# A change to a kernel

A Trainium2 kernel in raw Bass. Each change is traced through the code before it is run; then its result is given, and at the end why.

## The inputs

From the reference program:

~~~python
kernel_name = 'mk_cond_resid_d4_seqx_r4_20ee24'
~~~

The reference program's inputs, by name, type and shape:

~~~text
x: float32 [4, 512, 512]
cond_2048: float32 [4, 512]
L0_cond_W_emb: float32 [512, 1024]
L0_cond_b_emb: float32 [1024]
L0_cond_g_norm: float32 [512]
L0_cond_W_qkv: float32 [512, 1536]
L0_cond_g_q: float32 [32]
L0_cond_g_k: float32 [32]
L0_cond_W_out: float32 [512, 512]
L1_cond_W_ih: float32 [512, 1536]
L1_cond_W_hh: float32 [512, 1536]
L1_cond_b_ih: float32 [1536]
L1_cond_b_hh: float32 [1536]
L3_cond_b: float32 [512]
~~~

## The kernel

This version passes the check below. Parts that the changes do not touch are left out, as marked.

~~~python
import math
import concourse.bass as bass
from concourse import mybir
from contextlib import ExitStack
F32 = mybir.dt.float32
BF16 = mybir.dt.bfloat16
ALU = mybir.AluOpType
ACT = mybir.ActivationFunctionType
AX = mybir.AxisListType
B, T, D, HEADS = 4, 512, 512, 16
P = 128
C = D // P
NG = 4
DH = D // HEADS
TAPS = B
PAD = TAPS - 1
TP = T + PAD
TB = T // P
NI = C * B
EPS = 1e-6
NS = C * B
R_COND, R_GN, R_B3, R_BES, R_BEH, R_BN, R_GQ, R_GK, NR = 0, 4, 5, 6, 7, 8, 9, 10, 11
def build(nc, x, vec, w_emb, w_qk, w_v, w_out, w_rz, w_n, w_hh, b_rz, out):
    with ExitStack() as ctx:
        def sb(name, shape, dt=F32):
            return ctx.enter_context(nc.sbuf_tensor(name, shape, dt))
        def sem(name):
            return ctx.enter_context(nc.semaphore(name))
        ps = ctx.enter_context(nc.psum_tensor("ps", [P, 8 * 512], F32))
        bank = [ps[:, 512 * i:512 * i + 512] for i in range(8)]
        whh = sb("whh", [P, C, 3 * D])
        seq = sb("seq", [P, NI, TP])
        vecT = sb("vecT", [P, C, NR])
        ident = sb("ident", [P, P])
        arena = sb("arena", [P, 36608])
        def at(first, n):
            return arena[:, first:first + n]
        used = [0]
        def take(n):
            used[0] += n
            return at(used[0] - n, n)
        w_all = take(C * 3 * D)
        wqk = w_all[:, 0:8 * D].rearrange("p (c s k n) -> p c s k n", c=C, s=2, k=C)
        wv = w_all[:, 8 * D:12 * D].rearrange("p (k n) -> p k n", k=C)
        wout = take(C * D).rearrange("p (k n) -> p k n", k=C)
# ... lines 46 to 55 left out
        NPT = 3
# ... lines 57 to 59 left out
        oT = take(2 * C * T).rearrange("p (a c t) -> p a c t", a=2, c=C)
# ... lines 61 to 75 left out
        seq_cb = seq[:].rearrange("p (c b) t -> p c b t", c=C)
        s_apart = sem("s_apart")
        s_whh, s_wih, s_brz = sem("s_whh"), sem("s_wih"), sem("s_brz")
        PQ, PK, SS, OB = 4, 5, 6, 7
        l_vec, l_emb, l_v, l_out = sem("l_vec"), sem("l_emb"), sem("l_v"), sem("l_out")
        l_x = [sem(f"l_x{b}") for b in range(B)]
        l_qk = [sem(f"l_qk{c}") for c in range(C)]
        d_const, g_const = sem("d_const"), sem("g_const")
        p_emb, d_turn, d_mod, d_wout = sem("p_emb"), sem("d_turn"), sem("d_mod"), sem("d_wout")
        a_xsq, p_xs, a_rx, d_xn, g_xn = sem("a_xsq"), sem("p_xs"), sem("a_rx"), sem("d_xn"), sem("g_xn")
        p_proj, a_raw, a_sq = [[sem(f"{n}_{s}") for s in "qk"] for n in ("p_proj", "a_raw", "a_sq")]
        p_norm, a_ln, a_rn, d_n = [[sem(f"{n}_{s}") for s in "qk"] for n in ("p_norm", "a_ln", "a_rn", "d_n")]
        p_v, a_v, p_out, d_out = sem("p_v"), sem("a_v"), sem("p_out"), sem("d_out")
        p_s, d_max, d_top, p_top, a_top = sem("p_s"), sem("d_max"), sem("d_top"), sem("p_top"), sem("a_top")
# ... lines 90 to 95 stand in the diff
            return n >= 4 and n % 4 < 2
        def v_of(n, i):
            return n // 4 + 1, 2 * (n % 2) + i
        def out_of(n, i):
            return n // 4 - 1, 2 * (n % 2) + i
        def has_x(n):
            return n in (1, 5, 9)
        with nc.Block() as block:
            @block.sync
            def _(e):
                e.dma_start(vecT[:].rearrange("p c r -> p (c r)"), vec).then_inc(l_vec, 16)
                e.dma_start(seq_cb[:, :, 0, PAD:TP], x[:, :, 0, :]).then_inc(l_x[0], 16)
                for c in range(2):
                    e.dma_start(wqk[:, c].rearrange("p s k n -> p (s k n)"), w_qk[:, c, :]).then_inc(l_qk[c], 16)
                e.dma_start(wv.rearrange("p k n -> p (k n)"), w_v).then_inc(l_v, 16)
                for c in range(2, C):
                    e.dma_start(wqk[:, c].rearrange("p s k n -> p (s k n)"), w_qk[:, c, :]).then_inc(l_qk[c], 16)
                e.dma_start(seq_cb[:, :, 1, PAD:TP], x[:, :, 1, :]).then_inc(l_x[1], 16)
                e.dma_start(wout.rearrange("p k n -> p (k n)"), w_out).then_inc(l_out, 16)
# ... lines 115 to 127 stand in the diff
                    e.wait_ge(sem_, n)
                    e.sem_inc(s_apart, 1)
                def add_shift(b):
                    for c in range(C):
                        wait(d_xn, C * b + c + 1)
                        e.tensor_scalar(xnT[:, c], xnT[:, c], modT[:, 1, c, b:b + 1], 0.0, ALU.add, ALU.add
                                        ).then_inc(g_xn, 1)
                def add_first(n):
                    wait(a_exp, 8 * n + 4)
                    if n:
                        wait(p_sum, n)
                    e.tensor_tensor(acc, pT[:, (4 * n) % NPT], pT[:, (4 * n + 1) % NPT], ALU.add).then_inc(g_acc, 1)
                def add_third(n):
                    wait(g_acc, 2 * n + 1)
                    wait(a_exp, 8 * n + 6)
                    e.tensor_tensor(acc, acc, pT[:, (4 * n + 2) % NPT], ALU.add).then_inc(g_acc, 1)
                e.memset(ident[:], 0.0).then_inc(g_const, 1)
                wait(g_const, 1)
                e.affine_select(out=ident[:], in_=ident[:], compare_op=ALU.not_equal, fill=1.0, base=0,
                                pattern=[[-1, P]], channel_multiplier=1).then_inc(g_const, 1)
                e.memset(seq[:, :, 0:PAD], 0.0).then_inc(g_const, 1)
                add_shift(0)
                for n in range(NS):
                    add_first(n)
                    if has_x(n):
                        add_shift(n // 4 + 1)
                    add_third(n)
            @block.scalar
            def _(e):
                def squares_x(b):
# ... lines 158 to 160 left out
                    for c in range(C):
                        e.activation(xsq[:, c], seq_cb[:, c, b, PAD:TP], ACT.Square).then_inc(a_xsq, 1)
                def rms_x(b):
# ... lines 164 to 166 left out
                    e.activation(rxb, bank[SS], ACT.Ln, bias=eps[:], scale=1.0 / D).then_inc(a_rx, 1)
                    e.wait_ge(a_rx, 2 * b + 1)
                    e.activation(rxb, rxb, ACT.Exp, scale=-0.5).then_inc(a_rx, 1)
                def keep(s, n):
                    e.wait_ge(p_proj[s], n + 1)
                    if n:
                        e.wait_ge(d_n[s], n)
                    e.activation(raw[:, s], bank[PQ + s], ACT.Copy).then_inc(a_raw[s], 1)
                    if n:
                        e.wait_ge(p_norm[s], n)
                    e.activation(sqb[:, s], bank[PQ + s], ACT.Square).then_inc(a_sq[s], 1)
                def rms(s, n):
                    e.wait_ge(p_norm[s], n + 1)
                    e.activation(rnb[:, s], bank[SS], ACT.Ln, bias=eps[:], scale=1.0 / DH).then_inc(a_ln[s], 1)
# ... lines 181 to 191 left out
                def exponentials(n, j):
                    i = 4 * n + j
                    if i >= NPT:
                        e.wait_ge(p_pv, i - NPT + 1)
# ... lines 196 to 200 left out
                    for h in range(2):
                        e.wait_ge(p_st, 2 * i + h + 1)
                        e.activation(pT[:, i % NPT, 2 * h:2 * h + 2].rearrange("p g t -> p (g t)"),
                                     ps[:, 1024 * h:1024 * h + 1024], ACT.Exp).then_inc(a_exp, 1)
                def invert(n):
                    e.wait_ge(p_sum, n + 1)
                    if n:
                        e.wait_ge(d_o, n)
                    e.activation(rsum, bank[SS], ACT.Ln).then_inc(a_lsum, 1)
# ... lines 210 to 228 left out
                for n in range(NS):
# ... lines 230 to 237 left out
                    if n + 2 < NS:
# ... lines 239 to 242 left out
                    if n + 2 < NS:
                        keep(1, n + 2)
                        rms(0, n + 2)
                    exponentials(n, 2)
                    if n + 2 < NS:
                        rms(1, n + 2)
                    if has_v(n):
# ... lines 250 to 255 stand in the diff
                    e.wait_ge(a_rx, 2 * b + 2)
                    if b:
                        for s in range(2):
                            e.wait_ge(p_proj[s], C * b)
                        e.wait_ge(p_v, TB * b)
                    for c in range(C):
                        e.scalar_tensor_tensor(xnT[:, c], seq_cb[:, c, b, PAD:TP], modT[:, 0, c, b:b + 1], rxb,
                                               ALU.mult, ALU.mult).then_inc(d_xn, 1)
                def norm(s, n):
                    g = (gqs[:], vecT[:, 0, R_GK:R_GK + 1])[s]
# ... lines 266 to 268 left out
                    e.scalar_tensor_tensor((qT, kT)[s][:, n % 3], raw[:, s], g, rnb[:, s], ALU.mult, ALU.mult
                                           ).then_inc(d_n[s], 1)
# ... lines 271 to 286 left out
                def heads_out(n):
                    b, c = divmod(n, C)
                    e.wait_ge(a_rsum, n + 1)
                    if b >= 2:
                        e.wait_ge(p_out, C * (b - 1))
                    e.tensor_tensor(oT[:, b % 2, c], bank[OB], rsum, ALU.mult).then_inc(d_o, 1)
                def add_out(n, i):
                    b, c = out_of(n, i)
# ... lines 295 to 300 stand in the diff
                e.memset(ones_h[:], 1.0).then_inc(k, 1)
                e.memset(bank[PQ][:, 0:256], 0.0).then_inc(k, 1)
                e.memset(onesb[:], 0.0).then_inc(k, 1)
                e.memset(top_h[:], 0.0).then_inc(k, 1)
                e.wait_ge(k, 6)
                for g in range(NG):
                    q = slice(32 * g, 32 * g + 32)
# ... lines 308 to 311 left out
                e.tensor_scalar(gqs[:], vecT[:, 0, R_GQ:R_GQ + 1], float(DH) ** -0.5, None, ALU.mult).then_inc(k, 1)
                e.wait_ge(p_emb, 1)
                e.transpose(sT[:], bank[PQ][:, 0:256].rearrange("p (q c i) -> p q c i", q=2, c=C)).then_inc(d_turn, 1)
# ... lines 315 to 319 left out
                e.scalar_tensor_tensor(modT[:, 0], modT[:, 0], 1.0, vecT[:, :, R_GN:R_GN + 1].broadcast_to([P, C, B]),
                                       ALU.add, ALU.mult).then_inc(d_mod, 1)
# ... lines 322 to 333 left out
                for c in range(C):
                    d = wout[:, c, P * c:P * c + P]
                    e.tensor_tensor(d, d, ident[:], ALU.add).then_inc(d_wout, 1)
                for s in range(2):
                    for c in range(C):
                        e.tensor_copy(tap[:, :, B * c:B * c + B, s], vecT[:, c, 0:TAPS].rearrange("p (k a) -> p k a", a=1)
                                      .broadcast_to([P, TAPS, B]))
                        e.tensor_copy(b3x[:, B * c:B * c + B, s], vecT[:, c, R_B3:R_B3 + 1].broadcast_to([P, B]))
                for n in range(NS):
                    if n + 1 < NS:
                        maxima(n + 1, 0)
                    if has_out(n - 1):
                        add_out(n - 1, 1)
                    if n:
# ... lines 348 to 358 stand in the diff
                    if n + 2 < NS:
# ... lines 360 to 369 stand in the diff
                    for g in range(NG):
                        rows = slice(32 * g, 32 * g + 32)
                        last = e.matmul(dst[rows], w[:, rows], v, start=start, stop=stop)
                    return last
                def sums_x(b):
# ... lines 375 to 378 left out
                    for k in range(C):
                        e.wait_ge(a_xsq, C * b + k + 1)
                        product(bank[SS], ones[:], xsq[:, k], k == 0, k == C - 1).then_inc(p_xs, 1)
                def project(s, n, chunks):
                    b, c = divmod(n, C)
                    for k in chunks:
# ... lines 385 to 390 left out
                        last = product(bank[PQ + s], wqk[:, c, s, k], xnT[:, k], k == 0, k == C - 1)
                        if k == C - 1:
                            last.then_inc(p_proj[s], 1)
                def free(e, m, i, n):
                    if m >= -2 and has_v(m):
                        b, t = v_of(m, i)
                        e.wait_ge(a_v, TB * b + t + 1)
                    elif has_out(m):
                        b, c = out_of(m, i)
                        e.wait_ge(d_out, C * b + c + 1)
                    elif n >= 1:
                        e.wait_ge(a_sq[i], n)
                def norm(s, n):
# ... lines 404 to 416 left out
                    product(bank[SS], onesb[:], sqb[:, s], True, True).then_inc(p_norm[s], 1)
                def value_tile(n, i, chunks):
                    b, t = v_of(n, i)
                    for k in chunks:
# ... lines 421 to 424 left out
                        last = product(bank[PQ + i], xnT[:, k, P * t:P * t + P], wv[:, k], k == 0, k == C - 1)
                        if k == C - 1:
                            last.then_inc(p_v, 1)
                def out_tile(n, i, chunks):
                    b, c = out_of(n, i)
                    for k in chunks:
                        if k == 0:
                            if b == 0 and c == 0:
                                e.wait_ge(d_wout, C)
                            if c == 0:
                                e.wait_ge(d_o, C * b + C)
                            if n + 2 < NS:
                                e.wait_ge(a_sq[i], n + 3)
                            else:
                                free(e, 13 if n == NS else n - 1, i, 0)
                        last = product(bank[PQ + i], wout[:, k, P * c:P * c + P], oT[:, b % 2, k], k == 0, k == C - 1)
                        if k == C - 1:
                            last.then_inc(p_out, 1)
                def tile_x(n, i, chunks):
                    if has_v(n):
                        value_tile(n, i, chunks)
                    elif has_out(n):
                        out_tile(n, i, chunks)
                def scores(n, j):
                    if j == 0:
                        for s in range(2):
                            e.wait_ge(d_n[s], n + 1)
                    if n > 1 or (n and j):
                        e.wait_ge(a_exp, 8 * (n - 1) + 2 * j)
                    elif n or j:
                        e.wait_ge(d_max, 8 * n + 2 * j)
                    for g in range(NG):
# ... lines 457 to 462 stand in the diff
                    else:
                        e.wait_ge(a_lsum, n - 1)
                    e.wait_ge(d_top, n + 1)
                    for t in range(TB):
                        last = product(bank[SS][:, P * t:P * t + P], top_h[:, t], ident_h[:], True, True)
                    last.then_inc(p_top, 1)
                def shifted(n, j):
                    if j == 0:
                        e.wait_ge(a_top, n + 1)
                    if n + 1 == NS:
                        e.wait_ge(a_exp, 8 * n + 2 * j)
                    for g in range(NG):
                        if g % 2 == 0 and n + 1 < NS:
                            e.wait_ge(d_max, 8 * (n + 1) + 2 * j + g // 2 + 1)
                        q = slice(32 * g, 32 * g + 32)
                        e.matmul(bank[g], kT[q, n % 3, P * j:P * j + P], qT[q, n % 3], start=True, stop=False)
                    for g in range(NG):
                        q = slice(32 * g, 32 * g + 32)
                        last = e.matmul(bank[g], ones_h[q, :], mT[q, :], start=False, stop=True)
                        if g % 2:
                            last.then_inc(p_st, 1)
                def weigh(n, j):
                    b, c = divmod(n, C)
                    i = 4 * n + j
                    if j == 0:
                        e.wait_ge(a_v, TB * b + TB)
                        if n:
                            e.wait_ge(d_o, n)
                    e.wait_ge(a_exp, 2 * i + 2)
                    for g in range(NG):
                        h = slice(P * c + 32 * g, P * c + 32 * g + 32)
                        last = e.matmul(bank[OB][32 * g:32 * g + 32], v_nat[:, b % 2, j, h], pT[:, i % NPT, g],
                                        start=j == 0, stop=j == TB - 1)
                    last.then_inc(p_pv, 1)
                def sums(n):
                    e.wait_ge(a_top, min(n + 2, NS))
                    e.wait_ge(g_acc, 2 * n + 2)
                    for last_block in range(2):
                        src = pT[:, (4 * n + 3) % NPT] if last_block else acc
                        for g in range(NG):
                            last = e.matmul(bank[SS][32 * g:32 * g + 32], ones[:, 0:32], src[:, g], start=not last_block,
                                            stop=bool(last_block))
                    last.then_inc(p_sum, 1)
# ... lines 506 to 508 left out
                for k in range(C):
                    for G in range(NG):
                        last = e.matmul(bank[PQ][32 * G:32 * G + B, 0:256], vecT[:, k, 0:B], wemb[:, k, :, G, :],
                                        start=k == 0, stop=k == C - 1)
                last.then_inc(p_emb, 1)
# ... lines 514 to 523 left out
                scores(0, 0)
                project(1, 1, range(C))
                scores(0, 1)
                norm(0, 1)
                value_tile(-1, 0, range(C))
                scores(0, 2)
                norm(1, 1)
# ... lines 531 to 537 stand in the diff
                    if n:
                        weigh(n - 1, 3)
                        sums(n - 1)
                    shifted(n, 0)
                    if ahead:
                        project(0, n + 2, range(0, 3))
                    if more:
                        scores(n + 1, 1)
                    if ahead:
                        project(0, n + 2, range(3, 4))
                    weigh(n, 0)
# ... lines 549 to 561 left out
                    shifted(n, 2)
# ... lines 563 to 565 left out
                    if more:
                        scores(n + 1, 3)
                    tile_x(n, 0, range(3, 4))
                    weigh(n, 2)
                    tile_x(n, 1, range(0, 1))
                    shifted(n, 3)
# ... lines 572 to 659 stand in the diff
                return v
            if len(shape) == 3:
                return v.rearrange("p (a b) -> p a b", a=shape[1])
            return v.rearrange("p (a b c) -> p a b c", a=shape[1], b=shape[2])
        NH = NI // 2
# ... lines 665 to 670 left out
        z_d0 = tile([P, 2, HS])
        zero = tile([P, P])
        prd = tile([P, 2, TAPS * NI * 2])
        blk = tile([P, 2, P])
# ... lines 675 to 681 stand in the diff
        N_CLEAR = 9
        TILE_BLOCKS = B * 2 * NG + C * B
        def h_of(u, h):
            return hb[:, u, h, 0:HS].rearrange("p (i s) -> p i s", s=3)[:, :, 2]
        POOL_OPS = 9
        s_store = sem("out_store")
        stores = [(P * i, P) for i in range(TB - 1)] + [(T - P, 64), (T - 64, 32), (T - 32, 32)]
# ... lines 689 to 700 stand in the diff
                def bring_moving(q, k):
                    tile_, i = q // TILE_BLOCKS + 1, q % TILE_BLOCKS
                    if i < B * 2 * NG:
                        j = i % (2 * NG)
                        src = wrz[:, k, P * j:P * j + P]
                    else:
                        src = seq[:, B * k + i % B, PAD + P * tile_:PAD + P * tile_ + P]
                    e.dma_start(moving[:, k, :], src).then_inc(s_moving[k], 16)
# ... lines 709 to 716 stand in the diff
                    bring_moving(0, k)
                first = 2 * HALF
                for tile_ in range(TB - 1):
                    for i in range(TILE_BLOCKS):
                        q = tile_ * TILE_BLOCKS + i
                        for k in range(C):
                            if q + 1 < (TB - 1) * TILE_BLOCKS:
                                e.wait_ge(st["s_part"], C * q + k + 1)
                                bring_moving(q + 1, k)
                        if i < B * 2 * NG:
                            b, j = divmod(i, 2 * NG)
                            e.wait_ge(st["s_taken"], q + 2)
                            e.dma_start(gi_d[b, P * (tile_ + 1):P * (tile_ + 2), j, :], blk[:, j % 2]).then_inc(s_kept[j % 2], 16)
# ... lines 730 to 744 left out
                e.wait_ge(st["s_seed_z"], 2 * T)
                e.sem_inc(s_ring[0], 16 * NG)
# ... lines 747 to 750 left out
            def _(e):
                def step(t, u):
                    half = (e.snap(2 * t + 1), e.snap(2 * t + 2))
                    h4 = e.snap(2 * t + 4)
                    now = e.snap(t + PAD)
                    def turn_rn(h):
                        e.wait_ge(st["s_rn"], half[h])
# ... lines 758 to 760 left out
                    def turn_z(h):
                        e.wait_ge(st["s_z"], half[h])
# ... lines 763 to 765 left out
                    def scan_n(h):
                        e.wait_ge(st["s_sig"], half[h])
                        e.tensor_tensor_scan(pre[:, h], r_d0[:, h], trn[:, h, 1, 0:2 * NH], 0.0,
                                             ALU.mult, ALU.add).then_inc(st["s_pre"], 1)
                    def scan_h(h):
                        e.wait_ge(st["s_tanh"], half[h])
# ... lines 772 to 783 left out
                    e.tensor_tensor(x_now, x_now,
                                    hb[:, 1 - u, :, 0:HS].rearrange("p h (b c s) -> p h c b s", c=2, s=3)[:, :, :, :, 2],
                                    ALU.add).then_inc(st["s_x3"], 1)
# ... lines 787 to 791 left out
                def take_n(c, b, first, count):
                    e.wait_ge(st["s_part"], e.snap(count * C))
                    e.tensor_scalar(gate_of(c)[:, bass.ds(b, 1), first:first + P],
                                    bank[FB][:, 0:P].rearrange("p (a t) -> p a t", a=1), vecT[:, c, R_BN:R_BN + 1], None,
                                    ALU.add).then_inc(st["s_taken"], 1)
# ... lines 797 to 803 left out
                for h in range(2):
                    e.tensor_copy(h_of(0, h).rearrange("p (b c) -> p b c", b=B),
                                  vecT[:, 2 * h:2 * h + 2, 0:B].rearrange("p c b -> p b c")).then_inc(c, 1)
# ... lines 807 to 809 left out
                for tile_ in range(TB):
                    first = P * tile_
                    if tile_ + 1 < TB:
                        done = TILE_BLOCKS * tile_
# ... lines 814 to 821 left out
                        for c in range(C):
                            with e.Fori(0, B) as b:
                                for v in range(2):
                                    step(b * 2 + (first + 64 + 8 * c + v), v)
                                take_n(c, b, first + P, e.snap(b + (done + 2 * NG * B + B * c + 1)))
                        first += 96
                    with e.Fori(0, (P * (tile_ + 1) - first) // 2) as it:
                        for v in range(2):
                            step(it * 2 + (first + v), v)
            @block.scalar
            def _(e):
                e.wait_ge(st["s_clear"], N_CLEAR)
                e.preload_act_table_set("sigmoid_and_others")
                n_in = trn[:, :, 1, 0:2 * NH].rearrange("p h (i s) -> p h i s", s=2)[:, :, :, 1]
                def bring(t):
# ... lines 837 to 843 stand in the diff
                e.wait_ge(st["s_open"], 1)
                e.wait_ge(s_ring[0], 16 * NG)
                for h in range(2):
                    seed_rn(h, 0)
# ... lines 848 to 850 left out
                with e.Fori(0, T // RING) as it:
                    for v in range(RING):
                        u = v % 2
                        t = it * RING + v
                        s = (v + 1) % RING
                        half = (e.snap(2 * t + 1), e.snap(2 * t + 2))
# ... lines 857 to 867 left out
                        def new(h):
                            e.wait_ge(st["s_pre"], half[h])
# ... lines 870 to 872 left out
                        if s % HALF == 0:
                            e.wait_ge(s_ring[s // HALF], (it + (1 if s else 2)) * (16 * NG))
# ... lines 875 to 886 left out
            def _(e):
                wv = whh[:].rearrange("p c (q G n) -> p c q G n", q=3, G=NG)
                def step(t, u):
                    half = (e.snap(2 * t + 1), e.snap(2 * t + 2))
                    def products(dst, gates, h, k2):
                        n = len(range(3)[gates]) * 64
                        for k in (2 * k2, 2 * k2 + 1):
                            hv = h_of(u, k // 2).rearrange("p (b c) -> p b c", c=2)[:, :, k % 2]
                            for G in range(NG):
                                last = e.matmul(bank[dst[h]][32 * G:32 * G + B, 0:n], hv,
# ... lines 897 to 914 left out
                def part(stationary, chunks, q):
                    if 0 in chunks:
                        e.wait_ge(st["s_taken"], e.snap(q + 1))
                    for k in chunks:
                        e.wait_ge(s_moving[k], e.snap(q * 16 + 16))
                        for g in range(NG):
                            last = e.matmul(bank[FB][32 * g:32 * g + 32, 0:P], stationary(k, g), moving[:, k, :],
# ... lines 922 to 924 left out
                for b in RN + RZ:
                    for G in range(NG):
                        last = e.matmul(bank[b][32 * G:32 * G + B, 0:P], zero[:, 0:B], zero, start=True, stop=True)
                last.then_inc(st["s_open"], 1)
                for tile_ in range(TB):
                    first = P * tile_
                    if tile_ + 1 < TB:
                        done, rows = TILE_BLOCKS * tile_, PAD + P * (tile_ + 1)
# ... lines 933 to 949 left out
            def _(e):
                e.wait_ge(st["s_clear"], N_CLEAR)
                s = st["s_pool"]
                def wait(sem_, n):
                    e.wait_ge(sem_, n)
                    e.sem_inc(s_apart, 1)
                with e.Fori(0, T // 2) as it:
                    t = e.snap(it * 2)
                    t3 = e.snap(it * 2 + PAD)
                    wait(st["s_x3"], it * 2 + 2)
                    def conv(src, n):
                        for k in range(TAPS):
                            w = 2 * NI
                            last = e.tensor_tensor(prd[:, 0, w * k:w * k + w].rearrange("p (i s) -> p i s", s=2),
                                                   tap[:, k], src[:, :, bass.ds(t + k, 2)], ALU.mult)
                        last.then_inc(s, 1)
                        wait(s, it * POOL_OPS + n)
                        e.tensor_tensor(prd[:, 1, 0:64], prd[:, 0, 0:64], prd[:, 0, 64:128], ALU.add).then_inc(s, 1)
                        wait(s, it * POOL_OPS + n + 1)
                        e.tensor_tensor(prd[:, 1, 64:96], prd[:, 1, 0:32], prd[:, 1, 32:64], ALU.add).then_inc(s, 1)
                        wait(s, it * POOL_OPS + n + 2)
                    part = prd[:, 1, 64:96].rearrange("p (i s) -> p i s", s=2)
                    conv(seq, 1)
                    e.tensor_tensor(seq2[:, :, bass.ds(t3, 2)], seq[:, :, bass.ds(t3, 2)], part, ALU.add).then_inc(s, 1)
                    wait(s, it * POOL_OPS + 4)
                    conv(seq2, 5)
                    e.tensor_tensor(prd[:, 1, 96:128].rearrange("p (i s) -> p i s", s=2), part, b3x[:], ALU.add).then_inc(s, 1)
                    wait(s, it * POOL_OPS + 8)
                    e.tensor_tensor(seq[:, :, bass.ds(t, 2)], seq2[:, :, bass.ds(t3, 2)],
                                    prd[:, 1, 96:128].rearrange("p (i s) -> p i s", s=2), ALU.add).then_inc(s, 1)
                    wait(s, it * POOL_OPS + 9)
_INS = ['x', 'cond_2048', 'L0_cond_W_emb', 'L0_cond_b_emb', 'L0_cond_g_norm', 'L0_cond_W_qkv', 'L0_cond_g_q',
        'L0_cond_g_k', 'L0_cond_W_out', 'L1_cond_W_ih', 'L1_cond_W_hh', 'L1_cond_b_ih', 'L1_cond_b_hh', 'L3_cond_b']
def kernel(**inputs):
# ... lines 984 to 987 left out
    def rows(w):
# ... lines 989 to 995 left out
    def by_head(g):
        return np.broadcast_to(np.tile(g, NG)[:, None], (P, C))
# ... lines 998 to 1024 left out
~~~

## The check

Each version is built for the chip and then run in the instruction-level simulator with its race detector on. The run must end, and the outputs must be finite and agree with the reference within bounds. A version can fail by a data race, a semaphore race, a deadlock, NaN or inf, wrong values, a read of memory that it has not written, or a refusal by the build. The simulator fills memory that was never written with NaN and refuses most reads of bytes that still belong to an earlier tile.

## Change 1, to the kernel above

~~~diff
--- before.py
+++ after.py
@@ -90,6 +90,32 @@
         d_hi = sem("d_hi")
         p_st, a_exp, p_pv, g_acc = sem("p_st"), sem("a_exp"), sem("p_pv"), sem("g_acc")
         p_sum, a_lsum, a_rsum, d_o = sem("p_sum"), sem("a_lsum"), sem("a_rsum"), sem("d_o")
+        wrz = at(0, 8 * D).rearrange("p (k n) -> p k n", k=C)
+        wn = at(8 * D, 4 * D).rearrange("p (k n) -> p k n", k=C)
+        n_early = at(8192, C * 3 * P).rearrange("p (c b t) -> p c b t", c=C, b=3)
+        gi_n = at(9728, NI * (T + 1)).rearrange("p (i t) -> p i t", i=NI)
+        bias_rz = at(18432, 2 * D)
+        bias_hh = at(19456, 2 * D)
+        stg = (at(20992, 2 * D), at(22016, 2 * D), at(20992, 2 * D), at(6144, 2 * D))
+        SLOT, RING, HALF = 384, 16, 8
+        ring = at(19456, RING * SLOT).rearrange("p (s n) -> p s n", s=RING)
+        gi_d = nc.dram_tensor("gi_d", (B, T, 2 * NG, P), F32).ap()
+        s_wn, g_bias, g_sum, g_clear, s_bhn = sem("s_wn"), sem("g_bias"), sem("g_sum"), sem("g_clear"), sem("s_bhn")
+        g_unit, g_take, g_last, g_n = sem("g_unit"), sem("g_take"), sem("g_last"), sem("g_n")
+        g_store = [sem(f"g_store{b}") for b in range(B)]
+        s_ring = [sem("s_ring0"), sem("s_ring1")]
+        UNIT = (("n", 0), ("n", 1), (0, 0), (0, 1), ("n", 2), (1, 0), (1, 1), ("n", 3), (2, 0), (2, 1))
+        FINAL = (PQ, PK, 0, 1)
+        def broadcast(v):
+            return v.rearrange("(a n) -> a n", a=1).broadcast_to([P, v.shape[0]])
+        def gate_of(c):
+            return gi_n.rearrange("p (h b c) t -> p h c b t", h=2, c=2)[:, c // 2, c % 2]
+        def load_ring(e, half, first):
+            slots = slice(HALF * half, HALF * half + HALF)
+            for g in range(NG):
+                e.dma_start(ring[32 * g:32 * g + B, slots, 0:2 * P],
+                            gi_d[:, first:first + HALF, 2 * g:2 * g + 2, :].rearrange("b t q n -> b t (q n)")
+                            ).then_inc(s_ring[half], 16)
         def has_v(n):
             return n < 0 or (n % 4 >= 2 and n // 4 + 1 < B)
         def has_out(n):
@@ -115,13 +141,32 @@
                 for b in range(2, B):
                     e.dma_start(seq_cb[:, :, b, PAD:TP], x[:, :, b, :]).then_inc(l_x[b], 16)
                 e.dma_start(whh[:].rearrange("p k n -> p (k n)"), w_hh).then_inc(s_whh, 16)
+                e.wait_ge(p_v, TB * B)
+                e.dma_start(w_all[:, 8 * D:12 * D], w_n).then_inc(s_wn, 16)
                 for s in range(2):
                     e.wait_ge(p_proj[s], NS)
-                e.wait_ge(p_v, TB * B)
                 e.dma_start(w_all[:, 0:8 * D], w_rz).then_inc(s_wih, 16)
-                e.dma_start(w_all[:, 8 * D:12 * D], w_n).then_inc(s_wih, 16)
+                for s in range(2):
+                    e.wait_ge(d_n[s], NS)
+                e.dma_start(bias_rz, broadcast(b_rz[0:2 * D])).then_inc(g_bias, 16)
+                e.dma_start(bias_hh, broadcast(b_rz[2 * D:4 * D])).then_inc(g_bias, 16)
+                for b in range(B):
+                    if b + 1 < B:
+                        e.wait_ge(g_take, UNIT.index((b, 1)) + 1)
+                    else:
+                        e.wait_ge(g_clear, 1)
+                        for g in range(NG):
+                            v = b_rz[4 * D + P * g:4 * D + P * g + P]
+                            e.dma_start(ring[32 * g:32 * g + B, :, 2 * P:SLOT],
+                                        v.rearrange("(a s n) -> a s n", a=1, s=1).broadcast_to([B, RING, P])).then_inc(s_bhn, 16)
+                        e.wait_ge(g_take, len(UNIT) + 2)
+                    e.dma_start(gi_d[b, 0:P].rearrange("t j n -> t (j n)"), stg[b]).then_inc(g_store[b], 16)
+                for b in range(B):
+                    e.wait_ge(g_store[b], 16)
+                for half in range(2):
+                    load_ring(e, half, HALF * half)
+                e.wait_ge(s_bhn, NG * 16)
                 e.wait_ge(s_whh, 16)
-                e.wait_ge(s_wih, 32)
             @block.gpsimd
             def _(e):
                 def wait(sem_, n):
@@ -250,6 +295,15 @@
                         values(n, 0)
                     exponentials(n, 3)
                 invert(NS - 1)
+                e.preload_act_table_set("sigmoid_and_others")
+                e.wait_ge(p_pv, 4 * NS)
+                e.wait_ge(g_take, UNIT.index(("n", C - 1)) + 1)
+                for c in range(C):
+                    e.activation(gate_of(c)[:, 0:3, 0:P], n_early[:, c], ACT.Identity, bias=vecT[:, c, R_BN:R_BN + 1])
+                e.wait_ge(g_n, C)
+                for c in range(C):
+                    e.activation(gate_of(c)[:, 3, 0:P], bank[SS][:, P * c:P * c + P], ACT.Identity,
+                                 bias=vecT[:, c, R_BN:R_BN + 1])
             @block.vector
             def _(e):
                 def scale_x(b):
@@ -295,6 +349,21 @@
                     e.wait_ge(p_out, C * b + c + 1)
                     e.tensor_tensor(seq_cb[:, c, b, PAD:TP], seq_cb[:, c, b, PAD:TP], bank[PQ + i], ALU.add
                                     ).then_inc(d_out, 1)
+                def take(u):
+                    e.wait_ge(g_unit, u + 1)
+                    b, q = UNIT[u]
+                    if b == "n":
+                        e.tensor_copy(n_early[:, q].rearrange("p b t -> p (b t)"), bank[PQ + u % 2][:, 0:3 * P]
+                                      ).then_inc(g_take, 1)
+                    else:
+                        if b == 2 and q == 0:
+                            e.wait_ge(g_store[0], 16)
+                        part = slice(D * q, D * q + D)
+                        e.tensor_tensor(stg[b][:, part], bank[PQ + u % 2], bias_rz[:, part], ALU.add).then_inc(g_take, 1)
+                def sum_biases():
+                    e.wait_ge(g_bias, 32)
+                    e.tensor_tensor(bias_rz, bias_rz, bias_hh, ALU.add).then_inc(g_sum, 1)
+                    e.wait_ge(g_sum, 1)
                 k = d_const
                 e.memset(eps[:], EPS).then_inc(k, 1)
                 e.memset(ones[:], 1.0).then_inc(k, 1)
@@ -348,11 +417,17 @@
                         heads_out(n - 1)
                     if n + 1 < NS:
                         maxima(n + 1, 1)
+                        if n + 2 == NS:
+                            take(0)
                         maxima(n + 1, 2)
                     if n + 2 < NS:
                         norm(0, n + 2)
                     if has_x(n):
                         scale_x(n // 4 + 1)
+                    if n + 2 == NS:
+                        take(1)
+                        sum_biases()
+                        take(2)
                     if n + 1 < NS:
                         maxima(n + 1, 3)
                         split(n + 1)
@@ -360,10 +435,23 @@
                         norm(1, n + 2)
                     if has_out(n):
                         add_out(n, 0)
+                for u in range(3, len(UNIT)):
+                    take(u)
                 heads_out(NS - 1)
-                for n in (NS, NS + 1):
-                    for i in range(2):
-                        add_out(n, i)
+                for b in range(B - 1):
+                    e.wait_ge(g_store[b], 16)
+                e.wait_ge(d_o, NS)
+                e.memset(ring.rearrange("p s n -> p (s n)"), 0.0).then_inc(g_clear, 1)
+                for c in range(C):
+                    e.wait_ge(p_out, C * (B - 1) + c + 1)
+                    e.tensor_tensor(seq_cb[:, c, B - 1, PAD:TP], seq_cb[:, c, B - 1, PAD:TP], bank[FINAL[c]], ALU.add
+                                    ).then_inc(d_out, 1)
+                for q in range(2):
+                    part = slice(D * q, D * q + D)
+                    e.wait_ge(g_last, q + 1)
+                    e.tensor_tensor(stg[B - 1][:, part], bank[2 + q], bias_rz[:, part], ALU.add).then_inc(g_take, 1)
+                e.wait_ge(p_pv, 4 * NS)
+                e.memset(gi_n[:, :, T], 0.0)
             @block.tensor
             def _(e):
                 def product(dst, w, v, start, stop):
@@ -457,6 +545,50 @@
                         q = slice(32 * g, 32 * g + 32)
                         last = e.matmul(bank[g], qT[q, n % 3, P * j:P * j + P], kT[q, n % 3], start=True, stop=True)
                     last.then_inc(p_s, 1)
+                def gates(first, last):
+                    rows = slice(PAD, PAD + P)
+                    for p in range(first, last):
+                        u, k = divmod(p, C)
+                        b, q = UNIT[u]
+                        if u == 0 and k == 0:
+                            e.wait_ge(s_wn, 16)
+                            e.wait_ge(d_out, C * (B - 1))
+                        if u == 2 and k == 0:
+                            e.wait_ge(s_wih, 16)
+                        if u >= 2 and k == 0:
+                            e.wait_ge(g_take, u - 1)
+                        if b == "n":
+                            done = product(bank[PQ + u % 2][:, 0:3 * P], wn[:, k, P * q:P * q + P], seq[:, B * k:B * k + 3, rows],
+                                           k == 0, k == C - 1)
+                        else:
+                            done = product(bank[PQ + u % 2], seq[:, B * k + b, rows], wrz[:, k, D * q:D * q + D],
+                                           k == 0, k == C - 1)
+                        if k == C - 1:
+                            done.then_inc(g_unit, 1)
+                def out_last(c, chunks):
+                    for k in chunks:
+                        if k == 0 and c < 2:
+                            e.wait_ge(g_take, len(UNIT) - 1 + c)
+                        if k == 0 and c >= 2:
+                            e.wait_ge(a_exp, 8 * NS)
+                        if k == C - 1:
+                            e.wait_ge(d_o, NS)
+                        done = product(bank[FINAL[c]], wout[:, k, P * c:P * c + P], oT[:, (B - 1) % 2, k], k == 0, k == C - 1)
+                    if C - 1 in chunks:
+                        done.then_inc(p_out, 1)
+                def gates_last():
+                    rows = slice(PAD, PAD + P)
+                    for q in range(2):
+                        for k in range(C):
+                            if q == 0:
+                                e.wait_ge(d_out, C * (B - 1) + k + 1)
+                            done = product(bank[2 + q], seq[:, B * k + B - 1, rows], wrz[:, k, D * q:D * q + D], k == 0, k == C - 1)
+                        done.then_inc(g_last, 1)
+                    for c in range(C):
+                        for k in range(C):
+                            done = product(bank[SS][:, P * c:P * c + P], wn[:, k, P * c:P * c + P], seq[:, B * k + B - 1, rows],
+                                           k == 0, k == C - 1)
+                        done.then_inc(g_n, 1)
                 def turn_tops(n):
                     if n + 1 < NS:
                         e.wait_ge(a_ln[1], n + 2)
@@ -531,7 +663,7 @@
                 value_tile(-1, 1, range(C))
                 scores(0, 3)
                 turn_tops(0)
-                for n in range(NS):
+                for n in range(NS - 2):
                     more, ahead = n + 1 < NS, n + 2 < NS
                     if more:
                         scores(n + 1, 0)
@@ -572,88 +704,39 @@
                     tile_x(n, 1, range(1, 4))
                     if more:
                         turn_tops(n + 1)
-                weigh(NS - 1, 3)
-                sums(NS - 1)
-                for n in (NS, NS + 1):
-                    for i in range(2):
-                        out_tile(n, i, range(C))
-        SLOT, RING, HALF = 384, 16, 8
-        wrz = at(0, 8 * D).rearrange("p (k n) -> p k n", k=C)
-        wn = at(8 * D, 4 * D).rearrange("p (k n) -> p k n", k=C)
-        gi_n = at(6144, NI * (T + 1)).rearrange("p (i t) -> p i t", i=NI)
-        stg = at(14352, 2 * 2 * D).rearrange("p (s n) -> p s n", s=2)
-        bias_rz = at(17424, 2 * D)
-        ring = at(18448, RING * SLOT).rearrange("p (s n) -> p s n", s=RING)
-        seq2 = at(24592, NI * TP).rearrange("p (i t) -> p i t", i=NI)
-        bias_hh = at(24592, 2 * D)
-        gi_d = nc.dram_tensor("gi_d", (B, T, 2 * NG, P), F32).ap()
-        g_bias, g_sum, g_clear = sem("g_bias"), sem("g_sum"), sem("g_clear")
-        g_rz, g_n = sem("g_rz"), sem("g_n")
-        g_add, g_act = sem("g_add"), sem("g_act")
-        g_store = [sem("g_store0"), sem("g_store1")]
-        s_bhn = sem("s_bhn")
-        NB = 3
-        def broadcast(v):
-            return v.rearrange("(a n) -> a n", a=1).broadcast_to([P, v.shape[0]])
-        def gate_of(c):
-            return gi_n.rearrange("p (h b c) t -> p h c b t", h=2, c=2)[:, c // 2, c % 2]
-        with nc.Block() as block:
-            @block.sync
-            def _(e):
-                e.dma_start(bias_rz, broadcast(b_rz[0:2 * D])).then_inc(g_bias, 16)
-                e.dma_start(bias_hh, broadcast(b_rz[2 * D:4 * D])).then_inc(g_bias, 16)
-                e.wait_ge(g_clear, 1)
-                for g in range(NG):
-                    v = b_rz[4 * D + P * g:4 * D + P * g + P]
-                    e.dma_start(ring[32 * g:32 * g + B, :, 2 * P:SLOT],
-                                v.rearrange("(a s n) -> a s n", a=1, s=1).broadcast_to([B, RING, P])).then_inc(s_bhn, 16)
-                for b in range(B):
-                    e.wait_ge(g_add, 2 * b + 2)
-                    e.dma_start(gi_d[b, 0:P].rearrange("t j n -> t (j n)"), stg[:, b % 2]).then_inc(g_store[b % 2], 16)
-                e.wait_ge(s_bhn, NG * 16)
-                for i in range(2):
-                    e.wait_ge(g_store[i], 32)
-            @block.tensor
-            def _(e):
-                rows = slice(PAD, PAD + P)
-                for b in range(B):
-                    for q in range(2):
-                        u = 2 * b + q
-                        if u >= NB:
-                            e.wait_ge(g_add, u - NB + 1)
-                        for k in range(C):
-                            last = e.matmul(bank[u % NB], seq[:, B * k + b, rows], wrz[:, k, D * q:D * q + D],
-                                            start=k == 0, stop=k == C - 1)
-                        last.then_inc(g_rz, 1)
+                n = NS - 2
+                for j in range(4):
+                    scores(n + 1, j)
+                    if j == 0:
+                        weigh(n - 1, 3)
+                        sums(n - 1)
+                    else:
+                        weigh(n, j - 1)
+                        gates(5 * j - 2, 5 * j)
+                    shifted(n, j)
+                    gates(5 * j, 5 * j + 3)
+                turn_tops(n + 1)
+                n = NS - 1
+                for j in range(4):
+                    if j == 0:
+                        weigh(n - 1, 3)
+                        sums(n - 1)
+                    else:
+                        gates(16 + 5 * j, 19 + 5 * j)
+                        weigh(n, j - 1)
+                    shifted(n, j)
+                    if j < 3:
+                        gates(19 + 5 * j - (j == 0), 21 + 5 * j)
+                gates(34, C * len(UNIT))
+                weigh(n, 3)
+                sums(n)
+                for c in (2, 3, 0, 1):
+                    out_last(c, range(C - 1))
                 for c in range(C):
-                    if c >= 2:
-                        e.wait_ge(g_act, c - 1)
-                    for k in range(C):
-                        last = e.matmul(bank[NB + c % 2], wn[:, k, P * c:P * c + P], seq[:, B * k:B * k + B, rows],
-                                        start=k == 0, stop=k == C - 1)
-                    last.then_inc(g_n, 1)
-            @block.vector
-            def _(e):
-                e.memset(ring.rearrange("p s n -> p (s n)"), 0.0).then_inc(g_clear, 1)
-                e.memset(gi_n[:, :, T], 0.0)
-                e.wait_ge(g_bias, 32)
-                e.tensor_tensor(bias_rz, bias_rz, bias_hh, ALU.add).then_inc(g_sum, 1)
-                e.wait_ge(g_sum, 1)
-                for b in range(B):
-                    if b >= 2:
-                        e.wait_ge(g_store[b % 2], 16 * (b // 2))
-                    for q in range(2):
-                        u = 2 * b + q
-                        part = slice(D * q, D * q + D)
-                        e.wait_ge(g_rz, u + 1)
-                        e.tensor_tensor(stg[:, b % 2, part], bank[u % NB], bias_rz[:, part], ALU.add).then_inc(g_add, 1)
-            @block.scalar
-            def _(e):
-                for c in range(C):
-                    e.wait_ge(g_n, c + 1)
-                    e.activation(gate_of(c)[:, :, 0:P], bank[NB + c % 2].rearrange("p (b t) -> p b t", b=B), ACT.Identity,
-                                 bias=vecT[:, c, R_BN:R_BN + 1]).then_inc(g_act, 1)
-        used[0] = 32832
+                    out_last(c, range(C - 1, C))
+                gates_last()
+        seq2 = at(25600, NI * TP).rearrange("p (i t) -> p i t", i=NI)
+        used[0] = 33840
         def tile(shape):
             v = take(math.prod(shape[1:]))
             if len(shape) == 2:
@@ -675,7 +758,6 @@
         moving = tile([P, C, P])
         st = {n: sem(n) for n in ("s_clear", "s_open", "s_h", "s_rn", "s_z", "s_tr", "s_sig", "s_pre",
                                   "s_tanh", "s_seed_rn", "s_seed_z", "s_x3", "s_pool", "s_part", "s_taken")}
-        s_ring = [sem("s_ring0"), sem("s_ring1")]
         s_kept = [sem("s_kept0"), sem("s_kept1")]
         s_moving = [sem(f"s_moving{k}") for k in range(C)]
         RN, RZ, FB = (0, 1), (2, 3), 4
@@ -689,12 +771,6 @@
         def store(e, first, n):
             e.wait_ge(st["s_pool"], POOL_OPS * ((first + n) // 2))
             e.dma_start(out[:, :, first:first + n], seq[:, :, first:first + n]).then_inc(s_store, 16)
-        def load_ring(e, half, first):
-            slots = slice(HALF * half, HALF * half + HALF)
-            for g in range(NG):
-                e.dma_start(ring[32 * g:32 * g + B, slots, 0:2 * P],
-                            gi_d[:, bass.ds(first, HALF), 2 * g:2 * g + 2, :].rearrange("b t q n -> b t (q n)")
-                            ).then_inc(s_ring[half], 16)
         with nc.Block() as block:
             @block.sync
             def _(e):
@@ -709,8 +785,6 @@
                 def next_half(first):
                     e.wait_ge(st["s_seed_z"], 2 * (first - HALF))
                     load_ring(e, first // HALF % 2, first)
-                for half in range(2):
-                    load_ring(e, half, HALF * half)
                 for i in range(2):
                     e.sem_inc(s_kept[i], 16)
                 for k in range(C):
@@ -837,7 +911,7 @@
                     e.activation(n_in, gi_n[:, :, bass.ds(t, 1)].rearrange("p (h i) a -> p h (i a)", h=2), ACT.Copy)
                 def seed_rn(h, s):
                     e.activation(bank[RN[h]][:, 0:P].rearrange("p (q n) -> p q n", q=2),
-                                 at(18448 + SLOT * s + 64 * h, 512).rearrange("p (q w) -> p q w", q=2)[:, :, 0:64], ACT.Copy).then_inc(st["s_seed_rn"], 1)
+                                 at(19456 + SLOT * s + 64 * h, 512).rearrange("p (q w) -> p q w", q=2)[:, :, 0:64], ACT.Copy).then_inc(st["s_seed_rn"], 1)
                 def seed_z(h, s):
                     e.activation(bank[RZ[h]][:, 0:64], ring[:, s, P + 64 * h:P + 64 * h + 64], ACT.Copy
                                  ).then_inc(st["s_seed_z"], 1)
~~~

### Trace

1. Hunks in order.
 - Names: wrz, wn, n_early (8192–9728), gi_n (9728–17936), bias_rz (18432–19456), bias_hh (19456–20480), stg (20992, 22016, 20992, 6144), ring (19456–25600), new semaphores, `load_ring` with a plain slice.
 - sync: w_n moves after `p_v`; biases, stores and ring loads move into block 1.
 - scalar: a preload and eight Identity activations.
 - tensor: `gates`, `out_last`, `gates_last`; the loop stops at NS-2 and two unrolled heads follow.
 - The middle block goes; seq2 moves to 25600, `used[0] = 33840`.
 - Block 2: the ring loads go and the seed offset becomes 19456.

2. Layout. w_all is 4·3·512 = 6144 and wout 2048, ending at 8192. n_early is 4·3·128 = 1536, ending at 9728. gi_n is 16·513 = 8208, ending at 17936. ring is 16·384 = 6144, ending at 25600. seq2 is 16·515 = 8240, ending at 33840, equal to `used[0]`. The later tiles have 2768 columns of 36608 left; the printed ones (zero 128, prd 256, blk 256, moving 512, z_d0 small) need about 1200. Lines 665 to 670 are left out, so the total cannot be formed.

3. Is `first` in `load_ring` ever a register, where a plain slice would fail? `next_half` passes `first // HALF % 2`, which indexes the Python list `s_ring[half]`. That needs an integer, so the slice is static.

4. Coverage of gates. Head n=14: (0,3); (3,5),(5,8); (8,10),(10,13); (13,15),(15,18). Head n=15: (18,21); (21,24),(24,26); (26,29),(29,31); (31,34); then (34,40). All 40 products occur once in order. `tile_x` for 14 and 15 would do nothing: has_v needs 14//4+1 < 4, and has_out needs n%4 < 2. `ahead` is false there too.

5. Deadlock at the first units? `take(0)` sits after maxima(15,1) and needs p=3, issued after weigh(14,0). That needs d_o 14, from heads_out(13) earlier on vector, and exp(14,0), fed by shifted(14,0), which needs only maxima(15,0). The `d_out` wait for 12 needs add_out(13,1), which precedes take(0). maxima(15,2) needs scores(15,2), after gates(5,8), which waits on no take. p=8 (u=2) waits g_take 1, from take(0). take(2) needs p=11 in gates(10,13), after shifted(14,2), whose maxima came before take(1). p=12 waits g_take 2. scores(15,3) therefore issues, and maxima(15,3) and split(15) run. No cycle here.

6. Later units. p=16 waits g_take 3 (take(2)). p=20 waits g_take 4: take(3) comes after heads_out(14), which needs sums(14), already issued before gates(18,21). weigh(15,0) needs d_o 15, also heads_out(14). take(8) waits `g_store[0]`; sync stores b=0 at g_take 4 without depending on vector further on. b=1 waits 7 and b=2 waits 10, matching the UNIT positions. The run continues.

7. PSUM reuse. Unit u waits g_take u-1, meaning take(u-2), the previous reader of the same bank, is finished. u=0 and u=1 take over PQ and PK from the out tiles of n=13; `d_out` at 12 covers both adds, and those tiles had waited `a_sq[i]` 16. In `out_last`, c=2,3 use banks 0 and 1 after a_exp 128; c=0 waits 9 (take(8), PQ) and c=1 waits 10 (take(9), PK). Closed by those waits.

8. `out_last` splits k=0..2 from k=3. The four groups lie in four banks, so an opening `start` clears no other group's written-bits; the Trainium skill puts the clearing at one bank by the quadrants written. k=3 waits d_o 16: heads_out(15) follows the takes and needs sums(15), issued earlier. Chunks k=0..2 read heads 12 to 14, covered by d_o 15 at weigh(15,0). p_out then rises in order c=0..3, as the adds wait.

9. `gates_last` writes banks 2 and 3, whose last reader was exp(15,3), covered by a_exp 128. SS was read by invert(15); d_o 16 implies a_rsum 16 and so that read is over. The four groups in SS run one after another on distinct columns, so clearing bits harms no finished sum. Each k of q=0 waits `d_out` 12+k+1, so the b=3 rows are complete. Scalar waits g_n 4 before reading SS.

10. Does memory reuse within the late stage hold? w_n overwrites wv after all 16 p_v. w_rz overwrites wqk after p_proj 16. bias_hh, under the ring, is consumed by `sum_biases` before the vector memset. stg[0..2], also under the ring, are read by stores whose semaphores vector awaits before that memset. stg[3] covers part of wout, but its write follows g_last, and the engine finishes matmuls in order, so the wout reads are done. take(8) rewrites stg[0]'s bytes only after g_store[0].

11. gi_n is written by scalar after invert(15), hence after p_sum 16, and p_pv 64. Whether oT or rsum lies below 17936, or oT inside the ring, depends on lines 46 to 59, left out. The printed lines show neither overlap; the n_early and bias aliases rest on the same lines. No fault can be drawn from this.

12. Stores and ring. sync waits g_clear, fills the bhn columns, waits g_take 10+2 = 12 and stores b=3. All four g_store reach 16 before the ring loads read gi_d. Ring loads go in flight past the block; scalar waits `s_ring[0]` 64 and later half 1, the old counts, and they touch no tile memory. The dropped `s_wih` 32 is replaced by tensor's waits on s_wn and s_wih.

13. Shapes. n units write 384 columns from `seq[:, B*k:B*k+3, rows]`, and n_early is [3,128] per c, copied to `gate_of(c)[:, 0:3, 0:P]`; b=3 follows. rz units pair 128 stationary columns with 512 gate columns. Every VectorE instruction here has at most one PSUM input and 4-byte data. Identity is a filler function of the sort that the Trainium skill says appears in every table set.

14. Forecast: the traced waits, counts and bytes agree. The riskiest new access is the ring memset over stg and bias bytes, closed by `e.wait_ge(g_store[b], 16)`, with the unseen arena layout as the remaining doubt (a race if it is wrong). A pass is expected.

Verdict before the run: it passes the check (chance of passing: 79 in 100).

### Result

The version passed the check. It also gave the right result on a Trainium2 chip.

## Why change 1 passed

A near version failed with a data race:

~~~text
PsumBankConflict: PSUM bank conflict (core 0): Activation READ(ps) and the earlier PE WRITE(ps) both use PSUM bank 6, partitions 0-31, and nothing orders them: the earlier instruction is PE instruction #2861 and engine Activation is only synchronized with PE instructions through #2848.
Prior Instruction I-5183 :  PE Matmult out=[dt.float32@ps_set+3200:[[4096, 32], [1, 128]]] in=[dt.float32@seq_set+7728:[[8240, 128], [1, 128]], dt.float32@arena_set+5760:[[36608, 128], [1, 32]]] start_tensor_calc=False stop_tensor_calc=True tile_size=(128, 32) tile_position=(0, 0) 
[cut]
~~~

From that version to this one:

~~~diff
--- before.py
+++ after.py
@@ -301,6 +301,6 @@
                 for c in range(C):
                     e.activation(gate_of(c)[:, 0:3, 0:P], n_early[:, c], ACT.Identity, bias=vecT[:, c, R_BN:R_BN + 1])
+                e.wait_ge(g_n, C)
                 for c in range(C):
-                    e.wait_ge(g_n, c + 1)
                     e.activation(gate_of(c)[:, 3, 0:P], bank[SS][:, P * c:P * c + P], ACT.Identity,
                                  bias=vecT[:, c, R_BN:R_BN + 1])
~~~

The easiest place to break is PSUM bank 6 (`SS = 6`), where `gates_last` writes four column groups, `bank[SS][:, P * c:P * c + P]`, and ScalarE then reads the same four slices. The columns are disjoint but the bank is one. `e.wait_ge(g_n, C)` ahead of the reading loop holds every read until the fourth group's last matmul has raised `g_n` to 4, and PE issues nothing to that bank afterwards in this block.

The near version waited `g_n, c + 1` inside the loop, so a slice was read while PE was still filling later ones. Its message shows this. `ps_set+3200` is 6·512 + 128, the c = 1 slice. `arena_set+5760` is 4096 + 3·512 + 128, so k = 3, c = 1, first row group. That is the 13th of the group's 16 matmuls, and 2861 − 2848 = 13, so #2848 is likely the last matmul of c = 0, the one that raised `g_n` to 1. The read, likely that of c = 0, was ordered with that matmul and not with c = 1.

The deciding rule is in the message (same bank, partitions 0-31, nothing orders them), and the Trainium skill's PSUM page agrees: a TensorE write and a ScalarE read on one bank and quadrant collide even at disjoint columns. The near version on a chip: not run.

The trace in hindsight. The forecast was right. Step 9 decided it with "Scalar waits g_n 4 before reading SS", though it argued distinct columns only for written-bits and never stated that disjoint columns in one bank still conflict between two engines.

One step is false. Step 5 says `shifted(14,0)` "needs only maxima(15,0)"; at `j == 0` it also waits `e.wait_ge(a_top, n + 1)`, that is 15. The deadlock conclusion stands.

Step 14 ranked the ring memset as the riskiest access; the near version broke at bank `SS` instead. Steps 2 and 11 left the space total and the `oT`/`rsum` overlaps open on left-out lines; the build and the race detector found no fault there in this version.

To carry over. When several matmul groups share one PSUM bank and quadrant, TensorE writes them without waiting for the reads in between, and another engine drains the bank slice by slice, check that the first read waits for the last group's matmul, since a wait per slice then leaves the remaining writes to that bank unordered with the read.
